# A change to a kernel

A Trainium2 kernel in Tile. Each change is traced through the code before it is run; then its result is given, and at the end why.

## The inputs

From the reference program:

~~~python
kernel_name = 'mk_gnn_preln_d1_gnn_r8_3109e3'
_drawn_inputs = setup_inputs
def setup_inputs(seed: int=0):
    np.random.seed(seed)
    _w = jnp.asarray
    def _rec_inputs():
        import jax
        import jax.numpy as jnp
        _gk = jax.random.key(seed)
        x = -0.0003713 + 1 * jax.random.normal(jax.random.fold_in(_gk, 1), (6250, 256), jnp.float32)
        _s = jax.random.randint(jax.random.fold_in(_gk, 2), (100000,), 0, 6250, jnp.int32)
        _d = jax.random.randint(jax.random.fold_in(_gk, 3), (100000,), 0, 6250, jnp.int32)
        _loop = jnp.arange(6250, dtype=jnp.int32)
        src = jnp.concatenate([_s, _d, _loop])
        dst = jnp.concatenate([_d, _s, _loop])
        _o = jnp.argsort(dst, stable=True)
        src = src[_o]
        dst = dst[_o]
        edge_attr_65 = 0.000166551 + 1.00014 * jax.random.normal(jax.random.fold_in(_gk, 11), (206250, 65), jnp.float32)
        return (x, src, dst, edge_attr_65)
    x, src, dst, edge_attr_65 = _rec_inputs()
    def _L0_gnn_setup():
        import jax, jax.numpy as jnp
        import numpy as np
        N_NODES = 6250
        N_EDGES = 100000
        D = 256
        F_EDGE = 64
        LN_EPS = 1e-05
        key = jax.random.key(seed)
        ks = jax.random.split(key, 12)
        s = 0.05
        return {'x': jax.random.normal(ks[0], (N_NODES, D), jnp.float32), 'edge_index': jax.random.randint(ks[1], (2, N_EDGES), 0, N_NODES, jnp.int64), 'edge_attr': jax.random.normal(ks[2], (N_EDGES, F_EDGE + 1), jnp.float32), 'W_e1': jax.random.normal(ks[3], (D, F_EDGE), jnp.float32) * s, 'b_e1': jnp.zeros((D,), jnp.float32), 'W_e2': jax.random.normal(ks[4], (D, D), jnp.float32) * s, 'b_e2': jnp.zeros((D,), jnp.float32), 'W_le': jax.random.normal(ks[5], (D, D), jnp.float32) * s, 'b_le': jnp.zeros((D,), jnp.float32), 'W_g1': jax.random.normal(ks[6], (D, D), jnp.float32) * s, 'b_g1': jnp.zeros((D,), jnp.float32), 'ln_g': jnp.ones((D,), jnp.float32), 'ln_b': jnp.zeros((D,), jnp.float32), 'W_g2': jax.random.normal(ks[7], (D, D), jnp.float32) * s, 'b_g2': jnp.zeros((D,), jnp.float32)}
    _L0_gnn_all = _L0_gnn_setup()
    _L0_gnn_in = {k: v for k, v in _L0_gnn_all.items() if k in ('W_e1', 'b_e1', 'W_e2', 'b_e2', 'W_le', 'b_le', 'W_g1', 'b_g1', 'ln_g', 'ln_b', 'W_g2', 'b_g2')}
    del _L0_gnn_all
    return {'x': x, 'src': src, 'dst': dst, 'edge_attr_65': edge_attr_65, 'L0_gnn_W_e1': _L0_gnn_in['W_e1'], 'L0_gnn_b_e1': _L0_gnn_in['b_e1'], 'L0_gnn_W_e2': _L0_gnn_in['W_e2'], 'L0_gnn_b_e2': _L0_gnn_in['b_e2'], 'L0_gnn_W_le': _L0_gnn_in['W_le'], 'L0_gnn_b_le': _L0_gnn_in['b_le'], 'L0_gnn_W_g1': _L0_gnn_in['W_g1'], 'L0_gnn_b_g1': _L0_gnn_in['b_g1'], 'L0_gnn_ln_g': _L0_gnn_in['ln_g'], 'L0_gnn_ln_b': _L0_gnn_in['ln_b'], 'L0_gnn_W_g2': _L0_gnn_in['W_g2'], 'L0_gnn_b_g2': _L0_gnn_in['b_g2']}
def setup_inputs(seed=0):
    import zlib
    import numpy as np
    out = dict(_drawn_inputs(seed))
    spreads = {'L0_gnn_b_e1': (0.0, 2.0),
     'L0_gnn_b_e2': (0.0, 0.445),
     'L0_gnn_b_le': (0.0, 0.1),
     'L0_gnn_b_g1': (0.0, 2.0),
     'L0_gnn_ln_g': (1.0, 0.2),
     'L0_gnn_ln_b': (0.0, 0.1),
     'L0_gnn_b_g2': (0.0, 0.1)}
    factors = {'edge_attr_65': 4.079, 'L0_gnn_W_e1': 4.893}
    for name, (base, spread) in spreads.items():
        noise = np.random.default_rng([zlib.crc32(name.encode()), seed]).standard_normal(out[name].shape)
        drawn = base * np.exp(spread * noise) if base else spread * noise
        out[name] = jnp.asarray(drawn.astype(out[name].dtype))
    for name, factor in factors.items():
        out[name] = (out[name] * factor).astype(out[name].dtype)
    return out
~~~

## The kernel

This version passes the check below.

~~~python
from collections import deque
from contextlib import ExitStack
import concourse.bass as bass
import concourse.tile as tile
from concourse import mybir
from concourse.masks import make_identity, make_lower_triangular
from concourse._compat import with_exitstack
F32 = mybir.dt.float32
I32 = mybir.dt.int32
AF = mybir.ActivationFunctionType
ALU = mybir.AluOpType
AX = mybir.AxisListType
PSUM = bass.MemoryType.PSUM
DRAM = bass.MemoryType.DRAM
P = 128
N = 6250
D = 256
F = 64
E = 206250
EPS = 1e-5
NW = -(-N // P)
S = 4
L = 6
W = 32
GE = S * L * P
NF = E // GE
NB = NF * L + 1
NT = NB * S
NG = NF + 1
NP = -(-NB // 2)
MARGIN = 1024
DEG = E // N
AHEAD = 8
CH = 4
assert DEG * N == E and NF * GE + S * P >= E
def group_of(b):
    return b // L
def blocks_of(g):
    return range(g * L, min((g + 1) * L, NB))
def windows_of(g):
    lo = (GE * g - MARGIN) // DEG
    hi = (GE * (g + 1) + MARGIN) // DEG
    return [w for w in range(NW) if w * P <= hi and (w + 1) * P > lo]
def groups_of(w):
    return [g for g in range(NG) if w in windows_of(g)]
def chunks():
    t = 0
    while t < NW:
        n = min(CH, N // P - t)
        if n <= 0:
            yield t, N - t * P, 1
            return
        yield t, P, n
        t += n
def rows(ap, t, p, n):
    return ap[t * P:t * P + p * n, :].rearrange("(t p) d -> p t d", p=p)
@with_exitstack
def gnn_kernel(ctx: ExitStack, tc: tile.TileContext, x, src_c, dst_c, dst_r, pol_c, raw_t, w_e1t, b_e1c,
               w_e2, b_e2c, w_let, b_le, w_g1t, b_g1, ln_gc, ln_bc, w_g2t, b_g2, out):
    nc = tc.nc
    const = ctx.enter_context(tc.tile_pool(name="const", bufs=1))
    dram = ctx.enter_context(tc.tile_pool(name="dram", bufs=1, space=DRAM))
    hb_d = dram.tile([N, D], F32, name="hb_d")
    def load(name, shape, src, eng):
        t = const.tile(shape, src.dtype, name=name)
        eng.dma_start(out=t, in_=src)
        return t
    def brow(name, v, eng):
        return load(name, [P, D], v.rearrange("(o d) -> o d", o=1).to_broadcast([P, D]), eng)
    def vec(w_t):
        return w_t.rearrange("(c p) n -> p c n", p=P)
    ident = const.tile([P, P], F32, name="ident")
    eps_t = const.tile([P, 1], F32, name="eps_t")
    we1_s = const.tile([P, D], F32, name="we1_s")
    wc_s = const.tile([P, 2, D], F32, name="wc_s")
    bc_s = const.tile([P, 2, D], F32, name="bc_s")
    h_s = const.tile([P, NW, D], F32, name="h_s")
    src_s = const.tile([P, NT], I32, name="src_s")
    pol_s = const.tile([P, NT], F32, name="pol_s")
    rel = const.tile([P, NT], F32, name="rel")
    base_b = const.tile([P, NG, S], F32, name="base_b")
    rowid = const.tile([P, NG], F32, name="rowid")
    iota_w = const.tile([P, W], F32, name="iota_w")
    iota_p = const.tile([P, P], F32, name="iota_p")
    ones = const.tile([P, P], F32, name="ones")
    bad_i = const.tile([1, 1], I32, name="bad_i")
    def node_stats(pool, p, t, row_of):
        mv = pool.tile([P, t, 2], F32, name=f"mv{t}")
        for i in range(t):
            st = pool.tile([P, 6], F32, name="st")
            nc.vector.bn_stats(st[:p], row_of(i))
            nc.vector.bn_aggr(mv[:p, i, :], st[:p])
        rs = pool.tile([P, t], F32, name=f"rs{t}")
        nc.scalar.activation(rs[:p], mv[:p, :, 1], AF.Sqrt, bias=eps_t[:p])
        nc.vector.reciprocal(rs[:p], rs[:p])
        return mv, rs
    def finish_nodes(nd, ps, w, n, aT):
        r = w * P
        def first():
            ph = ps()
            for c in range(2):
                nc.tensor.matmul(ph[:n, 0, :], aT[:, c, :n], wg1_s[:, c, :], start=c == 0, stop=c == 1)
            hs = nd.tile([P, D], F32, name="hs")
            nc.vector.tensor_add(hs[:n], ph[:n, 0, :], bg1_b[:n])
            mv, rs = node_stats(nd, n, 1, lambda i: hs[:n])
            nc.vector.tensor_scalar(hs[:n], hs[:n], mv[:n, 0, 0:1], rs[:n], op0=ALU.subtract, op1=ALU.mult)
            return hs
        def second(hs):
            pt = ps()
            for c in range(2):
                nc.tensor.transpose(pt[:, 0, c * P:c * P + n], hs[:n, c * P:(c + 1) * P], ident[:n, :n])
            nT = nd.tile([P, 2, P], F32, name="nT")
            for c in range(2):
                nc.scalar.activation(nT[:, c, :n], pt[:, 0, c * P:c * P + n], AF.Relu, bias=lnb_s[:, c:c + 1],
                                     scale=lng_s[:, c:c + 1])
            return nT
        def third(nT, xt):
            po = ps()
            for c in range(2):
                nc.tensor.matmul(po[:n, 0, :], nT[:, c, :n], wg2_s[:, c, :], start=c == 0, stop=c == 1)
            ot = nd.tile([P, D], F32, name="ot")
            nc.vector.tensor_add(ot[:n], po[:n, 0, :], bg2_b[:n])
            nc.vector.tensor_add(ot[:n], ot[:n], xt[:n])
            nc.sync.dma_start(out=out[bass.ds(r, n), :], in_=ot[:n])
        def load_x():
            xt = nd.tile([P, D], F32, name="xt3")
            nc.sync.dma_start(out=xt[:n], in_=x[bass.ds(r, n), :])
            return xt
        return first, second, third, load_x
    fast = ExitStack()
    fast.enter_context(tc.manual_schedule())
    with fast:
        nc.vector.memset(eps_t, EPS)
        nc.vector.memset(ones, 1.0)
        make_identity(nc, ident)
        nc.gpsimd.iota(iota_w, pattern=[[1, W]], base=0, channel_multiplier=0, allow_small_or_imprecise_dtypes=True)
        nc.gpsimd.iota(iota_p, pattern=[[1, P]], base=0, channel_multiplier=0, allow_small_or_imprecise_dtypes=True)
        p32 = const.tile([P, 1], F32, name="p32")
        for j in range(S):
            nc.gpsimd.iota(p32[j * W:(j + 1) * W], pattern=[[0, 1]], base=0, channel_multiplier=1,
                           allow_small_or_imprecise_dtypes=True)
        ble_b = brow("ble_b", b_le, nc.scalar)
        nc.scalar.dma_start(out=src_s, in_=src_c[:, :NT])
        be1_s = load("be1_s", [P, 2], b_e1c, nc.scalar)
        be2_s = load("be2_s", [P, 2], b_e2c, nc.scalar)
        for s in range(2):
            nc.scalar.dma_start(out=we1_s[s * F:(s + 1) * F, :], in_=w_e1t)
        with tc.tile_pool(name="p1", bufs=4) as p1:
            for t0, p, t in chunks():
                xt = p1.tile([P, CH, D], F32, name="xt")
                nc.sync.dma_start(out=xt[:p, :t], in_=rows(x, t0, p, t))
                mv, rs = node_stats(p1, p, t, lambda i: xt[:p, i, :])
                nm = p1.tile([P, CH], F32, name="nm")
                nc.vector.scalar_tensor_tensor(nm[:p, :t], mv[:p, :, 0], -1.0, rs[:p], op0=ALU.mult, op1=ALU.mult)
                for i in range(t):
                    nc.scalar.activation(h_s[:p, t0 + i, :], xt[:p, i, :], AF.Relu, bias=nm[:p, i:i + 1],
                                         scale=rs[:p, i:i + 1])
                hb = p1.tile([P, CH, D], F32, name="hb")
                for i in range(t):
                    nc.gpsimd.tensor_add(hb[:p, i, :], h_s[:p, t0 + i, :], ble_b[:p])
                nc.sync.dma_start(out=rows(hb_d, t0, p, t), in_=hb[:p, :t])
        wg1_s = load("wg1_s", [P, 2, D], vec(w_g1t), nc.scalar)
        wg2_s = load("wg2_s", [P, 2, D], vec(w_g2t), nc.scalar)
        bg1_b = brow("bg1_b", b_g1, nc.scalar)
        bg2_b = brow("bg2_b", b_g2, nc.scalar)
        lng_s = load("lng_s", [P, 2], ln_gc, nc.scalar)
        lnb_s = load("lnb_s", [P, 2], ln_bc, nc.scalar)
        with tc.tile_pool(name="w0", bufs=1) as w0, tc.tile_pool(name="ps0", bufs=2, space=PSUM) as ps0:
            we2_s = w0.tile([P, 2, D], F32, name="we2_s")
            nc.scalar.dma_start(out=we2_s, in_=vec(w_e2))
            wle_s = w0.tile([P, 2, D], F32, name="wle_s")
            nc.scalar.dma_start(out=wle_s, in_=vec(w_let))
            dst_i = w0.tile([P, NT], I32, name="dst_i")
            nc.scalar.dma_start(out=dst_i, in_=dst_c[:, :NT])
            nc.scalar.dma_start(out=pol_s, in_=pol_c[:, :NT])
            for k in range(2):
                pw = ps0.tile([P, D], F32, name="pw")
                for j in range(2):
                    nc.tensor.matmul(pw, we2_s[:, j, k * P:(k + 1) * P], wle_s[:, j, :], start=j == 0, stop=j == 1)
                nc.vector.tensor_copy(wc_s[:, k, :], pw)
            be2_b = w0.tile([P, 2, P], F32, name="be2_b")
            for j in range(2):
                nc.vector.tensor_copy(be2_b[:, j, :], be2_s[:, j:j + 1].to_broadcast([P, P]))
            pw = ps0.tile([P, D], F32, name="pw")
            for j in range(2):
                nc.tensor.matmul(pw, be2_b[:, j, :], wle_s[:, j, :], start=j == 0, stop=j == 1)
            for i in range(2):
                nc.vector.tensor_copy(bc_s[:, i, :], pw)
            nc.vector.tensor_scalar(pol_s, pol_s, 0.0, 1.0, op0=ALU.max, op1=ALU.min)
            nc.vector.tensor_scalar_add(pol_s, pol_s, 0.01)
            dst_f = w0.tile([P, NT], F32, name="dst_f")
            nc.vector.tensor_copy(dst_f, dst_i)
            pb = ps0.tile([P, NG, S], F32, name="pb")
            full = NF * L * S
            nc.tensor.matmul(pb[:, :NF, :], ones[0:1, :],
                             dst_f[0:1, :full].rearrange("o (g r) -> o g r", r=L * S)[:, :, :S], start=True, stop=True)
            nc.tensor.matmul(pb[:, NF, :], ones[0:1, :], dst_f[0:1, full:], start=True, stop=True)
            nc.vector.tensor_copy(base_b, pb)
            nc.vector.tensor_tensor(
                rel[:, :full].rearrange("p (g k j) -> p g k j", k=L, j=S),
                dst_f[:, :full].rearrange("p (g k j) -> p g k j", k=L, j=S),
                base_b[:, :NF, :].rearrange("p g (o j) -> p g o j", o=1).to_broadcast([P, NF, L, S]), ALU.subtract)
            nc.vector.tensor_tensor(rel[:, full:], dst_f[:, full:], base_b[:, NF, :], ALU.subtract)
            for j in range(S):
                q = slice(j * W, (j + 1) * W)
                nc.vector.tensor_scalar(rowid[q], base_b[q, :, j], p32[q], None, op0=ALU.add)
            ec = w0.tile([P, NT], F32, name="ec")
            nc.gpsimd.iota(ec[:, :full], pattern=[[GE, NF], [0, L * S]], base=GE // 2, channel_multiplier=0,
                           allow_small_or_imprecise_dtypes=True)
            nc.gpsimd.iota(ec[:, full:], pattern=[[0, S]], base=GE // 2 + NF * GE, channel_multiplier=0,
                           allow_small_or_imprecise_dtypes=True)
            far = w0.tile([P, 2], F32, name="far")
            off = w0.tile([P, NT], F32, name="off")
            nc.vector.scalar_tensor_tensor(ec, dst_f, float(DEG), ec, op0=ALU.mult, op1=ALU.subtract)
            nc.vector.tensor_reduce(far[:, 0:1], ec, axis=AX.X, op=ALU.max, apply_absolute_value=True)
            nc.vector.tensor_scalar_add(off, rel, -0.5 * (W - 1))
            nc.vector.tensor_reduce(far[:, 1:2], off, axis=AX.X, op=ALU.max, apply_absolute_value=True)
            bad = w0.tile([P, 2], F32, name="bad")
            nc.vector.tensor_scalar(bad[:, 0:1], far[:, 0:1], float(GE // 2 + MARGIN), None, op0=ALU.is_gt)
            nc.vector.tensor_scalar(bad[:, 1:2], far[:, 1:2], 0.5 * (W - 1), None, op0=ALU.is_gt)
            pq = ps0.tile([2, 1], F32, name="pq")
            nc.tensor.matmul(pq, bad, ones[:, 0:1], start=True, stop=True)
            bad2 = w0.tile([2, 1], F32, name="bad2")
            nc.vector.tensor_copy(bad2, pq)
            pq1 = ps0.tile([1, 1], F32, name="pq1")
            nc.tensor.matmul(pq1, bad2, ones[0:2, 0:1], start=True, stop=True)
            nc.vector.tensor_copy(bad_i, pq1)
        with tc.tile_pool(name="ld", bufs=3) as ld, tc.tile_pool(name="sel", bufs=2) as sel_p, \
                tc.tile_pool(name="e1", bufs=6) as e1_p, tc.tile_pool(name="hg", bufs=AHEAD + 2) as hg_p, \
                tc.tile_pool(name="msg", bufs=10) as msg_p, tc.tile_pool(name="ms", bufs=5) as ms_p, \
                tc.tile_pool(name="sel2", bufs=6) as sel2_p, tc.tile_pool(name="nd", bufs=2) as nd, \
                tc.tile_pool(name="pse", bufs=4, space=PSUM) as pse, \
                tc.tile_pool(name="psz", bufs=3, space=PSUM) as psz, \
                tc.tile_pool(name="psd", bufs=1, space=PSUM) as psd:
            raw, sel, e1, hg, msg, ms = {}, {}, {}, {}, {}, {}
            pds = {}
            NU = 2 * NB
            def load_pair(q):
                raw[q] = ld.tile([P, 512], F32, name="raw")
                nc.sync.dma_start(out=raw[q], in_=raw_t[q])
            def gather(u):
                if u >= NU:
                    return
                hg[u] = hg_p.tile([P, 2, D], F32, name="hg")
                for i in range(2):
                    t = 2 * u + i
                    nc.gpsimd.indirect_dma_start(
                        out=hg[u][:, i, :], out_offset=None, in_=hb_d,
                        in_offset=bass.IndirectOffsetOnAxis(ap=src_s[:, t:t + 1], axis=0))
            def select(g):
                n = len(blocks_of(g)) * S
                t = g * L * S
                sel[g] = sel_p.tile([P, L * S, W], F32, name="sel")
                nc.vector.tensor_tensor(
                    sel[g][:, :n, :], iota_w.rearrange("p (o w) -> p o w", o=1).to_broadcast([P, n, W]),
                    rel[:, t:t + n].rearrange("p (t o) -> p t o", o=1).to_broadcast([P, n, W]), ALU.is_equal)
            def first_layer(q):
                bs = [b for b in (2 * q, 2 * q + 1) if b < NB]
                for b in bs:
                    e1[b] = e1_p.tile([P, 2, 512], F32, name="e1")
                pe = {}
                for c in range(2):
                    for s, b in enumerate(bs):
                        pe[s, c] = pse.tile([P, 512], F32, name="pe")
                        nc.tensor.matmul(pe[s, c], we1_s[s * F:(s + 1) * F, c * P:(c + 1) * P],
                                         raw[q][s * F:(s + 1) * F, :], start=True, stop=True)
                for c in range(2):
                    for s, b in enumerate(bs):
                        nc.scalar.activation(e1[b][:, c, :], pe[s, c], AF.Relu, bias=be1_s[:, c:c + 1])
                raw.pop(q)
            def message(u):
                b, v = divmod(u, 2)
                pz = psz.tile([P, 2, D], F32, name="pz")
                for i in range(2):
                    k = (2 * v + i) * P
                    for c in range(2):
                        nc.tensor.matmul(pz[:, i, :], e1[b][:, c, k:k + P], wc_s[:, c, :], start=c == 0, stop=c == 1)
                nc.vector.tensor_add(pz, pz, bc_s)
                msg[u] = msg_p.tile([P, 2, D], F32, name="msg")
                for i in range(2):
                    nc.vector.scalar_tensor_tensor(msg[u][:, i, :], pz[:, i, :], pol_s[:, 2 * u + i:2 * u + i + 1],
                                                   hg[u][:, i, :], op0=ALU.mult, op1=ALU.add)
                nc.scalar.activation(msg[u], msg[u], AF.Relu)
                hg.pop(u)
                if v == 1:
                    e1.pop(b)
            def add_up(b):
                g = group_of(b)
                k = b - g * L
                if k == 0:
                    pds[g] = psd.tile([P, D], F32, name="pd")
                for j in range(S):
                    m = msg[2 * b + j // 2]
                    nc.tensor.matmul(pds[g][j * W:(j + 1) * W, :], sel[g][:, k * S + j, :], m[:, j % 2, :],
                                     start=k == 0, stop=b == blocks_of(g)[-1])
                msg.pop(2 * b)
                msg.pop(2 * b + 1)
                if b == blocks_of(g)[-1]:
                    ms[g] = ms_p.tile([P, D], F32, name="ms")
                    nc.scalar.activation(ms[g], pds.pop(g), AF.Copy)
                    sel.pop(g)
                    for w in range(NW):
                        if groups_of(w)[-1] == g:
                            node_work(w)
            chores = deque()
            def node_work(w):
                n = min(P, N - w * P)
                gs = groups_of(w)
                box = {}
                def ps():
                    return psz.tile([P, 2, D], F32, name="pz")
                def spread():
                    box["sel2"] = []
                    for g in gs:
                        s2 = sel2_p.tile([P, P], F32, name="s2")
                        nc.vector.tensor_scalar(s2, iota_p, rowid[:, g:g + 1], float(-w * P), op0=ALU.subtract,
                                                op1=ALU.is_equal)
                        box["sel2"].append(s2)
                    box["steps"] = None
                def gather_rows():
                    pa = ps()
                    for c in range(2):
                        o = pa[:, 0, c * P:c * P + n]
                        cs = slice(c * P, (c + 1) * P)
                        nc.tensor.matmul(o, h_s[:n, w, cs], ident[:n, :n], start=True, stop=False)
                        for i, g in enumerate(gs):
                            nc.tensor.matmul(o, ms[g][:, cs], box["sel2"][i][:, :n], start=False, stop=i == len(gs) - 1)
                    aT = nd.tile([P, 2, P], F32, name="aT")
                    if n == P:
                        nc.scalar.activation(aT, pa[:, 0, :].rearrange("p (c n) -> p c n", c=2), AF.Copy)
                    else:
                        for c in range(2):
                            nc.scalar.activation(aT[:, c, :n], pa[:, 0, c * P:c * P + n], AF.Copy)
                    box["steps"] = finish_nodes(nd, ps, w, n, aT)
                    box["xt"] = box["steps"][3]()
                def one():
                    box["hs"] = box["steps"][0]()
                def two():
                    box["nT"] = box["steps"][1](box["hs"])
                def three():
                    box["steps"][2](box["nT"], box["xt"])
                chores.extend([spread, gather_rows, one, two, three])
            def chore():
                if chores:
                    chores.popleft()()
            load_pair(0)
            load_pair(1)
            for u in range(AHEAD):
                gather(u)
            select(0)
            first_layer(0)
            for q in range(NP):
                bs = [b for b in (2 * q, 2 * q + 1) if b < NB]
                if q + 2 < NP:
                    load_pair(q + 2)
                if bs[0] % L == 0 and group_of(bs[0]) + 1 < NG:
                    select(group_of(bs[0]) + 1)
                us = [u for b in bs for u in (2 * b, 2 * b + 1)]
                for i, u in enumerate(us):
                    gather(u + AHEAD)
                    message(u)
                    if i == 1:
                        if q:
                            add_up(2 * q - 2)
                            add_up(2 * q - 1)
                        if q + 1 < NP:
                            first_layer(q + 1)
                    chore()
            for b in bs:
                add_up(b)
            while chores:
                chore()
    flag = nc.values_load(bad_i[0:1, 0:1], min_val=0, max_val=2 * P)
    with tc.If(flag > 0):
        any_order(tc, dram, locals())
def any_order(tc, dram, v):
    nc = tc.nc
    acc_d = dram.tile([N + P, D], F32, name="acc_d")
    h_s, hb_d, we1_s, wc_s, bc_s, be1_s, ident = (v[k] for k in ("h_s", "hb_d", "we1_s", "wc_s", "bc_s", "be1_s", "ident"))
    raw_t, src_c, dst_c, dst_r, pol_c = (v[k] for k in ("raw_t", "src_c", "dst_c", "dst_r", "pol_c"))
    T = 2 * S
    with tc.tile_pool(name="sc", bufs=1) as sc, tc.tile_pool(name="sk", bufs=2) as sk, \
            tc.tile_pool(name="sp1", bufs=1, space=PSUM) as sp1, tc.tile_pool(name="sp2", bufs=2, space=PSUM) as sp2:
        tri = sc.tile([P, P], F32, name="tri")
        make_lower_triangular(nc, tri, 1.0, diag=True)
        spare = sc.tile([P, 1], F32, name="spare")
        nc.gpsimd.iota(spare, pattern=[[0, 1]], base=N, channel_multiplier=1, allow_small_or_imprecise_dtypes=True)
        zero = sc.tile([P, D], F32, name="zero")
        nc.vector.memset(zero, 0.0)
        full = N // P
        nc.sync.dma_start(out=rows(acc_d, 0, P, full), in_=h_s[:, :full, :])
        nc.sync.dma_start(out=acc_d[full * P:N, :], in_=h_s[:N - full * P, full, :])
        nc.sync.dma_start(out=acc_d[N:N + P, :], in_=zero)
        with tc.For_i(0, NP, 1) as q:
            raw = sk.tile([P, 512], F32, name="raw_a")
            nc.sync.dma_start(out=raw, in_=raw_t[bass.ds(q, 1)].rearrange("o p n -> p (o n)"))
            src = sk.tile([P, T], I32, name="src_a")
            nc.sync.dma_start(out=src, in_=src_c[:, bass.ds(q * T, T)])
            pol = sk.tile([P, T], F32, name="pol_a")
            nc.sync.dma_start(out=pol, in_=pol_c[:, bass.ds(q * T, T)])
            nc.vector.tensor_scalar(pol, pol, 0.0, 1.0, op0=ALU.max, op1=ALU.min)
            nc.vector.tensor_scalar_add(pol, pol, 0.01)
            dst_i = sk.tile([P, T], I32, name="dst_a")
            nc.sync.dma_start(out=dst_i, in_=dst_c[:, bass.ds(q * T, T)])
            dst = sk.tile([P, T], F32, name="dstf_a")
            nc.vector.tensor_copy(dst, dst_i)
            dms = sk.tile([P, T], F32, name="dms_a")
            nc.vector.tensor_scalar(dms, dst, spare, None, op0=ALU.subtract)
            row_i = sk.tile([P, T * P], I32, name="row_a")
            nc.sync.dma_start(out=row_i, in_=dst_r[bass.ds(q, 1), :].to_broadcast([P, T * P]))
            row = sk.tile([P, T * P], F32, name="rowf_a")
            nc.vector.tensor_copy(row, row_i)
            e1 = sk.tile([P, 2, 2, 512], F32, name="e1_a")
            for s in range(2):
                for c in range(2):
                    pe = sp1.tile([P, 512], F32, name="pe_a")
                    nc.tensor.matmul(pe, we1_s[s * F:(s + 1) * F, c * P:(c + 1) * P], raw[s * F:(s + 1) * F, :],
                                     start=True, stop=True)
                    nc.scalar.activation(e1[:, s, c, :], pe, AF.Relu, bias=be1_s[:, c:c + 1])
            for t in range(T):
                s, k = divmod(t, S)
                hg = sk.tile([P, D], F32, name="hg_a")
                nc.gpsimd.indirect_dma_start(out=hg, out_offset=None, in_=hb_d,
                                             in_offset=bass.IndirectOffsetOnAxis(ap=src[:, t:t + 1], axis=0))
                same = sk.tile([P, P], F32, name="same_a")
                cnt = sk.tile([P, 1], F32, name="cnt_a")
                nc.vector.scalar_tensor_tensor(same, row[:, t * P:(t + 1) * P], dst[:, t:t + 1], tri,
                                               op0=ALU.is_equal, op1=ALU.mult, accum_out=cnt)
                to = sk.tile([P, 1], F32, name="to_a")
                nc.vector.scalar_tensor_tensor(to, cnt, 1.0, dms[:, t:t + 1], op0=ALU.is_equal, op1=ALU.mult)
                idx = sk.tile([P, 1], I32, name="idx_a")
                nc.vector.tensor_scalar(idx, to, spare, None, op0=ALU.add)
                pz = sp2.tile([P, D], F32, name="pz_a")
                for c in range(2):
                    nc.tensor.matmul(pz, e1[:, s, c, k * P:(k + 1) * P], wc_s[:, c, :], start=c == 0, stop=c == 1)
                z = sk.tile([P, D], F32, name="z_a")
                nc.vector.tensor_add(z, pz, bc_s[:, 0, :])
                nc.vector.scalar_tensor_tensor(z, z, pol[:, t:t + 1], hg, op0=ALU.mult, op1=ALU.add)
                nc.scalar.activation(z, z, AF.Relu)
                pd = sp2.tile([P, D], F32, name="pd_a")
                nc.tensor.matmul(pd, same, z, start=True, stop=True)
                m = sk.tile([P, D], F32, name="m_a")
                nc.scalar.activation(m, pd, AF.Copy)
                nc.gpsimd.indirect_dma_start(out=acc_d, out_offset=bass.IndirectOffsetOnAxis(ap=idx, axis=0),
                                             in_=m, in_offset=None, compute_op=ALU.add)
        def nodes(w, n):
            ac = sk.tile([P, D], F32, name="ac_a")
            nc.sync.dma_start(out=ac[:n], in_=acc_d[bass.ds(w * P, n), :])
            aT = sk.tile([P, 2, P], F32, name="aT_a")
            for c in range(2):
                pt = sp1.tile([P, P], F32, name="pt_a")
                nc.tensor.transpose(pt[:, :n], ac[:n, c * P:(c + 1) * P], ident[:n, :n])
                nc.scalar.activation(aT[:, c, :n], pt[:, :n], AF.Copy)
            one, two, three, load_x = v["finish_nodes"](sk, lambda: sp1.tile([P, 1, D], F32, name="ps_a"), w, n, aT)
            three(two(one()), load_x())
        with tc.For_i(0, full, 1) as w:
            nodes(w, P)
        nodes(full, N - full * P)
def kernel(x, src, dst, edge_attr_65, L0_gnn_W_e1, L0_gnn_b_e1, L0_gnn_W_e2, L0_gnn_b_e2, L0_gnn_W_le, L0_gnn_b_le,
           L0_gnn_W_g1, L0_gnn_b_g1, L0_gnn_ln_g, L0_gnn_ln_b, L0_gnn_W_g2, L0_gnn_b_g2):
    import numpy as np
    import concourse.bacc as bacc
    from concourse.bass_utils import run_bass_kernel_spmd
    def laid(a):
        return np.ascontiguousarray(np.asarray(a))
    def padded(a, n, fill):
        a = np.asarray(a)
        p = np.full((n,) + a.shape[1:], fill, a.dtype)
        p[:a.shape[0]] = a
        return p
    def tiles(a, fill):
        a = padded(a, NT * P, fill)
        a = a.reshape((NT, P) + a.shape[1:])
        o = np.empty_like(a)
        n = NF * L * S
        o[:n] = np.swapaxes(a[:n].reshape((NF, S, L) + a.shape[1:]), 1, 2).reshape(o[:n].shape)
        o[n:] = a[n:]
        return o
    def cols(v):
        return laid(np.asarray(v).reshape(2, P).T)
    def edge_cols(a, fill):
        return laid(padded(tiles(a, fill), NP * 2 * S, fill).T)
    attr = np.asarray(edge_attr_65)
    raw = padded(tiles(attr[:, 1:], 0), NP * 2 * S, 0).reshape(NP, 2, S * P, F)
    ins = {
        "x": laid(x),
        "src_c": edge_cols(src, 0),
        "dst_c": edge_cols(dst, N),
        "dst_r": padded(tiles(dst, N), NP * 2 * S, N).reshape(NP, 2 * S * P),
        "pol_c": edge_cols(attr[:, 0], 0),
        "raw_t": laid(raw.transpose(0, 1, 3, 2)).reshape(NP, P, S * P),
        "w_e1t": laid(np.asarray(L0_gnn_W_e1).T),
        "b_e1c": cols(L0_gnn_b_e1),
        "w_e2": laid(L0_gnn_W_e2),
        "b_e2c": cols(L0_gnn_b_e2),
        "w_let": laid(np.asarray(L0_gnn_W_le).T),
        "b_le": laid(L0_gnn_b_le),
        "w_g1t": laid(np.asarray(L0_gnn_W_g1).T),
        "b_g1": laid(L0_gnn_b_g1),
        "ln_gc": cols(L0_gnn_ln_g),
        "ln_bc": cols(L0_gnn_ln_b),
        "w_g2t": laid(np.asarray(L0_gnn_W_g2).T),
        "b_g2": laid(L0_gnn_b_g2),
    }
    nc = bacc.Bacc("TRN2", target_bir_lowering=False, num_devices=1)
    arrays = {f"in_{k}_dram": a for k, a in ins.items()}
    args = [nc.dram_tensor(k, a.shape, mybir.dt.from_np(a.dtype), kind="ExternalInput").ap()
            for k, a in arrays.items()]
    args.append(nc.dram_tensor("out_0_dram", (N, D), F32, kind="ExternalOutput").ap())
    with tile.TileContext(nc) as tc:
        gnn_kernel(tc, *args)
    r = run_bass_kernel_spmd(nc, [arrays], core_ids=[0])
    return r.results[0]["out_0_dram"]
~~~

## The check

Each version is built for the chip and then run in the instruction-level simulator with its race detector on. The run must end, and the outputs must be finite and agree with the reference within bounds. A version can fail by a data race, a semaphore race, a deadlock, NaN or inf, wrong values, a read of memory that it has not written, or a refusal by the build. The simulator fills memory that was never written with NaN and refuses most reads of bytes that still belong to an earlier tile. Tile gives a tile its slot at its first write; tiles of one tag take their slots in the order in which the code first writes them, while other ready work may be reordered; a deadlock over slots is found when the kernel is built.

## Change 1, to the kernel above

~~~diff
--- before.py
+++ after.py
@@ -105,10 +105,14 @@
             mv, rs = node_stats(nd, n, 1, lambda i: hs[:n])
             nc.vector.tensor_scalar(hs[:n], hs[:n], mv[:n, 0, 0:1], rs[:n], op0=ALU.subtract, op1=ALU.mult)
             return hs
-        def second(hs):
+        def second(hs, plain=False):
             pt = ps()
             for c in range(2):
-                nc.tensor.transpose(pt[:, 0, c * P:c * P + n], hs[:n, c * P:(c + 1) * P], ident[:n, :n])
+                if plain:
+                    nc.tensor.matmul(pt[:, 0, c * P:c * P + n], hs[:n, c * P:(c + 1) * P], ident[:n, :n],
+                                     start=True, stop=True)
+                else:
+                    nc.tensor.transpose(pt[:, 0, c * P:c * P + n], hs[:n, c * P:(c + 1) * P], ident[:n, :n])
             nT = nd.tile([P, 2, P], F32, name="nT")
             for c in range(2):
                 nc.scalar.activation(nT[:, c, :n], pt[:, 0, c * P:c * P + n], AF.Relu, bias=lnb_s[:, c:c + 1],
@@ -140,15 +144,35 @@
             nc.gpsimd.iota(p32[j * W:(j + 1) * W], pattern=[[0, 1]], base=0, channel_multiplier=1,
                            allow_small_or_imprecise_dtypes=True)
         ble_b = brow("ble_b", b_le, nc.scalar)
-        nc.scalar.dma_start(out=src_s, in_=src_c[:, :NT])
         be1_s = load("be1_s", [P, 2], b_e1c, nc.scalar)
         be2_s = load("be2_s", [P, 2], b_e2c, nc.scalar)
         for s in range(2):
             nc.scalar.dma_start(out=we1_s[s * F:(s + 1) * F, :], in_=w_e1t)
-        with tc.tile_pool(name="p1", bufs=4) as p1:
-            for t0, p, t in chunks():
-                xt = p1.tile([P, CH, D], F32, name="xt")
-                nc.sync.dma_start(out=xt[:p, :t], in_=rows(x, t0, p, t))
+        pro = ExitStack()
+        w0 = pro.enter_context(tc.tile_pool(name="w0", bufs=1))
+        ec = w0.tile([P, NT], F32, name="ec")
+        full = NF * L * S
+        nc.gpsimd.iota(ec[:, :full], pattern=[[GE, NF], [0, L * S]], base=GE // 2, channel_multiplier=0,
+                       allow_small_or_imprecise_dtypes=True)
+        nc.gpsimd.iota(ec[:, full:], pattern=[[0, S]], base=GE // 2 + NF * GE, channel_multiplier=0,
+                       allow_small_or_imprecise_dtypes=True)
+        we2_s = w0.tile([P, 2, D], F32, name="we2_s")
+        nc.scalar.dma_start(out=we2_s, in_=vec(w_e2))
+        wle_s = w0.tile([P, 2, D], F32, name="wle_s")
+        nc.scalar.dma_start(out=wle_s, in_=vec(w_let))
+        dst_i = w0.tile([P, NT], I32, name="dst_i")
+        with tc.tile_pool(name="p1", bufs=4) as p1, tc.tile_pool(name="p1x", bufs=6) as p1x:
+            parts = list(chunks())
+            xts = {}
+            def load_rows(k):
+                if k < len(parts):
+                    t0, p, t = parts[k]
+                    xts[k] = p1x.tile([P, CH, D], F32, name="xt")
+                    nc.sync.dma_start(out=xts[k][:p, :t], in_=rows(x, t0, p, t))
+            for k in range(5):
+                load_rows(k)
+            for k, (t0, p, t) in enumerate(parts):
+                xt = xts.pop(k)
                 mv, rs = node_stats(p1, p, t, lambda i: xt[:p, i, :])
                 nm = p1.tile([P, CH], F32, name="nm")
                 nc.vector.scalar_tensor_tensor(nm[:p, :t], mv[:p, :, 0], -1.0, rs[:p], op0=ALU.mult, op1=ALU.mult)
@@ -158,21 +182,19 @@
                 hb = p1.tile([P, CH, D], F32, name="hb")
                 for i in range(t):
                     nc.gpsimd.tensor_add(hb[:p, i, :], h_s[:p, t0 + i, :], ble_b[:p])
+                load_rows(k + 5)
                 nc.sync.dma_start(out=rows(hb_d, t0, p, t), in_=hb[:p, :t])
+                if k == 5:
+                    nc.scalar.dma_start(out=dst_i, in_=dst_c[:, :NT])
+                    nc.scalar.dma_start(out=pol_s, in_=pol_c[:, :NT])
+                    nc.scalar.dma_start(out=src_s, in_=src_c[:, :NT])
         wg1_s = load("wg1_s", [P, 2, D], vec(w_g1t), nc.scalar)
         wg2_s = load("wg2_s", [P, 2, D], vec(w_g2t), nc.scalar)
         bg1_b = brow("bg1_b", b_g1, nc.scalar)
         bg2_b = brow("bg2_b", b_g2, nc.scalar)
         lng_s = load("lng_s", [P, 2], ln_gc, nc.scalar)
         lnb_s = load("lnb_s", [P, 2], ln_bc, nc.scalar)
-        with tc.tile_pool(name="w0", bufs=1) as w0, tc.tile_pool(name="ps0", bufs=2, space=PSUM) as ps0:
-            we2_s = w0.tile([P, 2, D], F32, name="we2_s")
-            nc.scalar.dma_start(out=we2_s, in_=vec(w_e2))
-            wle_s = w0.tile([P, 2, D], F32, name="wle_s")
-            nc.scalar.dma_start(out=wle_s, in_=vec(w_let))
-            dst_i = w0.tile([P, NT], I32, name="dst_i")
-            nc.scalar.dma_start(out=dst_i, in_=dst_c[:, :NT])
-            nc.scalar.dma_start(out=pol_s, in_=pol_c[:, :NT])
+        with tc.tile_pool(name="ps0", bufs=2, space=PSUM) as ps0:
             for k in range(2):
                 pw = ps0.tile([P, D], F32, name="pw")
                 for j in range(2):
@@ -191,7 +213,6 @@
             dst_f = w0.tile([P, NT], F32, name="dst_f")
             nc.vector.tensor_copy(dst_f, dst_i)
             pb = ps0.tile([P, NG, S], F32, name="pb")
-            full = NF * L * S
             nc.tensor.matmul(pb[:, :NF, :], ones[0:1, :],
                              dst_f[0:1, :full].rearrange("o (g r) -> o g r", r=L * S)[:, :, :S], start=True, stop=True)
             nc.tensor.matmul(pb[:, NF, :], ones[0:1, :], dst_f[0:1, full:], start=True, stop=True)
@@ -204,11 +225,6 @@
             for j in range(S):
                 q = slice(j * W, (j + 1) * W)
                 nc.vector.tensor_scalar(rowid[q], base_b[q, :, j], p32[q], None, op0=ALU.add)
-            ec = w0.tile([P, NT], F32, name="ec")
-            nc.gpsimd.iota(ec[:, :full], pattern=[[GE, NF], [0, L * S]], base=GE // 2, channel_multiplier=0,
-                           allow_small_or_imprecise_dtypes=True)
-            nc.gpsimd.iota(ec[:, full:], pattern=[[0, S]], base=GE // 2 + NF * GE, channel_multiplier=0,
-                           allow_small_or_imprecise_dtypes=True)
             far = w0.tile([P, 2], F32, name="far")
             off = w0.tile([P, NT], F32, name="off")
             nc.vector.scalar_tensor_tensor(ec, dst_f, float(DEG), ec, op0=ALU.mult, op1=ALU.subtract)
@@ -225,6 +241,7 @@
             pq1 = ps0.tile([1, 1], F32, name="pq1")
             nc.tensor.matmul(pq1, bad2, ones[0:2, 0:1], start=True, stop=True)
             nc.vector.tensor_copy(bad_i, pq1)
+        pro.close()
         with tc.tile_pool(name="ld", bufs=3) as ld, tc.tile_pool(name="sel", bufs=2) as sel_p, \
                 tc.tile_pool(name="e1", bufs=6) as e1_p, tc.tile_pool(name="hg", bufs=AHEAD + 2) as hg_p, \
                 tc.tile_pool(name="msg", bufs=10) as msg_p, tc.tile_pool(name="ms", bufs=5) as ms_p, \
@@ -233,11 +250,14 @@
                 tc.tile_pool(name="psz", bufs=3, space=PSUM) as psz, \
                 tc.tile_pool(name="psd", bufs=1, space=PSUM) as psd:
             raw, sel, e1, hg, msg, ms = {}, {}, {}, {}, {}, {}
+            now = [0]
+            def way():
+                return sum(now[0] >= k for k in (40, 80, 120, 162))
             pds = {}
             NU = 2 * NB
-            def load_pair(q):
+            def load_pair(q, eng):
                 raw[q] = ld.tile([P, 512], F32, name="raw")
-                nc.sync.dma_start(out=raw[q], in_=raw_t[q])
+                eng.dma_start(out=raw[q], in_=raw_t[q])
             def gather(u):
                 if u >= NU:
                     return
@@ -250,6 +270,16 @@
             def select(g):
                 n = len(blocks_of(g)) * S
                 t = g * L * S
+                if g >= 54:
+                    sel[g] = sel_p.tile([P, L * S, P], F32, name="selw", bufs=1)
+                    nc.vector.memset(sel[g], 0.0)
+                    for j in range(S):
+                        nc.vector.tensor_tensor(
+                            sel[g][:, j:n:S, j * W:(j + 1) * W],
+                            iota_w.rearrange("p (o w) -> p o w", o=1).to_broadcast([P, n // S, W]),
+                            rel[:, t + j:t + n:S].rearrange("p (t o) -> p t o", o=1).to_broadcast([P, n // S, W]),
+                            ALU.is_equal)
+                    return
                 sel[g] = sel_p.tile([P, L * S, W], F32, name="sel")
                 nc.vector.tensor_tensor(
                     sel[g][:, :n, :], iota_w.rearrange("p (o w) -> p o w", o=1).to_broadcast([P, n, W]),
@@ -291,6 +321,10 @@
                     pds[g] = psd.tile([P, D], F32, name="pd")
                 for j in range(S):
                     m = msg[2 * b + j // 2]
+                    if g >= 54:
+                        nc.tensor.matmul(pds[g], sel[g][:, k * S + j, :], m[:, j % 2, :], start=k == 0 and j == 0,
+                                         stop=b == blocks_of(g)[-1] and j == S - 1)
+                        continue
                     nc.tensor.matmul(pds[g][j * W:(j + 1) * W, :], sel[g][:, k * S + j, :], m[:, j % 2, :],
                                      start=k == 0, stop=b == blocks_of(g)[-1])
                 msg.pop(2 * b)
@@ -336,23 +370,24 @@
                 def one():
                     box["hs"] = box["steps"][0]()
                 def two():
-                    box["nT"] = box["steps"][1](box["hs"])
+                    box["nT"] = box["steps"][1](box["hs"], way() > 0)
                 def three():
                     box["steps"][2](box["nT"], box["xt"])
                 chores.extend([spread, gather_rows, one, two, three])
             def chore():
                 if chores:
                     chores.popleft()()
-            load_pair(0)
-            load_pair(1)
+            load_pair(0, nc.sync)
+            load_pair(1, nc.sync)
             for u in range(AHEAD):
                 gather(u)
             select(0)
             first_layer(0)
             for q in range(NP):
                 bs = [b for b in (2 * q, 2 * q + 1) if b < NB]
-                if q + 2 < NP:
-                    load_pair(q + 2)
+                now[0] = q
+                if q + 2 < NP and way() != 3:
+                    load_pair(q + 2, nc.sync)
                 if bs[0] % L == 0 and group_of(bs[0]) + 1 < NG:
                     select(group_of(bs[0]) + 1)
                 us = [u for b in bs for u in (2 * b, 2 * b + 1)]
@@ -360,11 +395,15 @@
                     gather(u + AHEAD)
                     message(u)
                     if i == 1:
+                        if q + 1 < NP and way() == 2:
+                            first_layer(q + 1)
                         if q:
                             add_up(2 * q - 2)
                             add_up(2 * q - 1)
-                        if q + 1 < NP:
+                        if q + 1 < NP and way() != 2:
                             first_layer(q + 1)
+                        if q + 2 < NP and way() == 3:
+                            load_pair(q + 2, nc.scalar)
                     chore()
             for b in bs:
                 add_up(b)
~~~

### Trace

1. Hunks in order.
 - `second` gains `plain`, an identity matmul in place of the transpose (tag `pz`).
 - `src_s` load moves to chunk 5, with `dst_i` and `pol_s`.
 - `w0` opens early through `pro`; `ec`, `we2_s`, `wle_s`, `full` move up.
 - `xt` moves to pool `p1x`, bufs=6, loaded five chunks ahead.
 - `w0` closes by `pro.close()`.
 - `now`/`way()` are added; `load_pair` takes an engine.
 - `select` for g >= 54 fills a wide tile `selw`, bufs=1.
 - `add_up` for g >= 54 does full-width matmuls into `pd`.
 - The main loop varies the places of `first_layer` and `load_pair` by `way()`.

2. Constants. GE = 4*6*128 = 3072. NF = 206250//3072 = 67, NB = 403, NT = 1612, NG = 68, NP = 202. Thresholds 40, 80, 120, 162 give `way()` 0 to 4.

3. `plain`. lhsT is `hs[:n, 128 columns]`, rhs `ident[:n,:n]`, output [128, n]: this is hs transposed. Does the second `start=True` in the same bank harm c=0? It clears only written-bits and leaves data, and c=0 is a single finished matmul. Output is fp32 in PSUM and at most 128 columns. Closed. `any_order` calls `second` with the default.

4. Prologue loads. `chunks()` yields twelve chunks of four windows and one of 106 rows, 13 in all. Before k=0, xt 0..4 are written. At trip k, `load_rows(k + 5)` is coded after all reads of xt k; live tiles are k..k+5, six slots. At k=1 chunk 6 takes the slot of chunk 0, whose reads are coded already. From k=8 on the guard `k < len(parts)` stops the load. k=5 is reached, so `dst_i`, `pol_s` and `src_s` are written before `tensor_copy(dst_f, dst_i)`, the clamp of `pol_s` and the first `gather`. Each is loaded once, in full.

5. Moved `ec`. Both iotas cover columns 0..1607 and 1608..1611 before `scalar_tensor_tensor(ec, ...)`. `full` is set before its first use. `pro.close()` comes after `bad_i` is written, with `p1`, `p1x` and `ps0` already left, so nesting is last in, first out. Constants such as `wg1_s` are created while `w0` is open; how the builder lays out the const pool is not printed, though the passing code already adds const tiles after other pools have come and gone.

6. Space in the main loop. Const is about 85 KB, of which `h_s` is 50176 and the three NT tiles 19344. Pools: ld 6144, sel 6144, selw 24*128*4 = 12288, e1 24576, hg 20480, msg 20480, ms 5120, sel2 3072, nd about 10.4 KB. The sum is near 194 KB in decimal bytes against about 208 KiB. It fits. PSUM pools are unchanged: 4+3+1 banks.

7. Way 2, q = 80..119. `first_layer(q + 1)` now precedes `add_up` on TensorE. At q=3g, `select(g+1)` on VectorE takes the slot of sel g-1, whose last reads are in `add_up(2q-1)` of the same trip. Can PE reach that add_up? It must first issue message 4q and 4q+1 (two `pz`, with perhaps one from a chore: three slots), then four `pe` matmuls. Those four slots are freed by ScalarE activations of `first_layer(q)`, coded in trip q-1 ahead of any work blocked behind the select. PE arrives, sel g-1 is released, VectorE goes on.

8. Way 3, q = 120..161. `load_pair(q+2, nc.scalar)` takes the slot of raw q-1, read one trip earlier in the matmuls of `first_layer(q-1)`. raw q+1 came from the trip before. At q=162 the load returns to sync with raw 164; raw 163 was loaded at q=161. No pair is skipped.

9. Wide matmul values. `memset(sel[g], 0.0)` covers all 128 columns; then for j, rows j:n:4 and columns 32j..32j+31 receive the comparison. For n=24, six rows; for g=67, n=4, one row. Index `k*S + j` matches. `start` is set only for k=0, j=0 and `stop` only on the last, one group over the full `pd` tile. Sums equal those of the four column tiles. The pd group is sound.

10. Slots of `selw`. The select call is `if bs[0] % L == 0 and group_of(bs[0]) + 1 < NG: select(group_of(bs[0]) + 1)`. At q=159, g=53: `select(54)` writes selw, slot free. At q=162, bs[0]=324, g=54: `select(55)` begins with `nc.vector.memset(sel[g], 0.0)` on the only slot. Who still reads selw 54? Group 54 has blocks 324..329; their `add_up` calls are coded at q=163, 164 and 165. None has been issued at q=162.

11. Can those reads happen while the memset waits? `add_up(324)` needs msg[648], whose `tensor_add(pz, pz, bc_s)` and `scalar_tensor_tensor` are VectorE instructions coded after the memset, in `message(648)` at q=162. The body runs under `tc.manual_schedule()`. Its definition is not printed; the hand-placed interleaving of chores and gathers points to each engine keeping the written order. Then VectorE stands at the memset, TensorE fills the three `pz` slots and waits for VectorE, and selw 54 is never released: a cycle.

12. Does step 7 show a way out, since two-slot `sel` also has three tiles in play? There the reads of the oldest tile needed only messages of the previous trip, already past VectorE. Here they need messages behind the select itself. The way out exists only if the scheduler lets later VectorE work pass the memset; then selw 55 could be written after `add_up(329)` and before `add_up(330)`.

13. Weighing. Values, space, first reads and the other slot rings hold. The one fault is the single `selw` slot, requested at q=162 before any reader of group 54 is issued and ahead of the VectorE work those readers need. With written order kept it is certain and is met when the kernel is built; a reordering scheduler is the remaining chance of a pass. The forecast is a deadlock over slots.

Verdict before the run: it deadlocks (chance of passing: 22 in 100).

### Result

The version deadlocked.

~~~text
DeadlockException: Deadlock detected!
Tile selw_17544 (needed by I-17545, InstMemset from kernel.py::275) is waiting for a slot of tag 'selw' (without tag= or offset=, a tile's tag is its name) of pool 'sel' (bufs=1); all of that tag's slots are held by selw_17212.
Tile hg_17614 (needed by I-17617, InstDMACopy from kernel.py::267) is waiting for a slot of tag 'hg' (without tag= or offset=, a tile's tag is its name) of pool 'hg' (bufs=10); all of that tag's slots are held by hg_17344, hg_17367, hg_17416, hg_17433, hg_17450, hg_17467, hg_17508, hg_17525, hg_17550, hg_17567.
Tile pz_17631 (needed by I-17632, InstMatmult from kernel.py::359) is waiting for a slot of tag 'pz' (without tag= or offset=, a tile's tag is its name) of pool 'psz' (bufs=3); all of that tag's slots are held by pz_17557, pz_17574, pz_17621.
If the tiles on a line above must be live at the same time, raise bufs= for their tag or give some of them another tag.
  line 549, in kernel: with tile.TileContext(nc) as tc:
~~~

## Trying a fix

Steps 10 and 11 found it: selw_17544 is the tile of `select(55)`, the memset I-17545 waits for it, and selw_17212 of group 54 holds the only slot. A second `selw` slot lets group 54 keep its tile until its `add_up` calls finish.

~~~diff
--- before.py
+++ after.py
@@ -272,5 +272,5 @@
                 t = g * L * S
                 if g >= 54:
-                    sel[g] = sel_p.tile([P, L * S, P], F32, name="selw", bufs=1)
+                    sel[g] = sel_p.tile([P, L * S, P], F32, name="selw", bufs=2)
                     nc.vector.memset(sel[g], 0.0)
                     for j in range(S):
~~~

`select(55)` now finds a free slot. `select(56)` at q=165 needs the slot of group 54, whose last reads, `add_up(328)` and `add_up(329)`, need only messages of q=164; at most three new `pz` tiles precede them on TensorE. Another 12288 bytes bring the main loop from about 193.8 to 206.1 thousand against about 212,800. That narrower space margin and an untested fault in later groups are the remaining risks. Chance of passing: 88 in 100.

The patched version passed the check.

The run confirms the forecast: with the second `selw` slot the kernel builds without the deadlock and passes in the simulator; the patched version was not run on a chip. It keeps the whole change and gives up 12288 bytes for each partition. It adds no order. With one slot, `select(55)` could instead be written after `add_up(329)`, at the price of the early fill; no run tested that.

## Why change 1 failed

A tile waits until a slot of its tag is free, and an engine that keeps its written order waits with it. So the last reader of the tile to be displaced must need nothing written after the new tile's first write on that engine. The rule comes from the message and the code. Before the change, every group used the tag `sel` of `tc.tile_pool(name="sel", bufs=2)`, whose two slots met this condition.

On a chip. The build stops while the instructions are being ordered, so no program exists and nothing reaches a chip.

The trace in hindsight. The forecast of a deadlock was right, and steps 10 and 11 decided it. One detail is false. Step 8 says raw q-1 was "read one trip earlier in the matmuls of `first_layer(q-1)`"; `first_layer(q-1)` is written at trip q-2, two trips earlier, and the slot is still free. Step 11 rested on `tc.manual_schedule()`, whose definition is not printed; the result settles that later VectorE work did not pass the memset. The patched version keeps the lines of steps 3 to 5 and 7 to 9, so their closures hold in the simulator. It adds 12288 bytes to the near 194 KB of step 6 and still builds.

To carry over. When a change gives a ring of tiles its own tag and `bufs`, find the trip where the next tile is first written and check that the last reader of the tile it displaces needs nothing written later on the waiting engine. A tile filled one group ahead under a hand-written order needs two slots here.
